# Rescheduling the setup tail, the first tile and the last tile of a hand-synchronised gated cross-attention and FFN kernel

A Trainium2 kernel in raw Bass, reviewed for correctness before it was run.

## The reference

~~~python
import numpy as np
import jax
import jax.numpy as jnp
def _softmax(x, axis=-1):
    return jax.nn.softmax(x, axis=axis)
def _gelu(x):
    return jax.nn.gelu(x, approximate=True)
def _silu(x):
    return jax.nn.silu(x)
def _sigmoid(x):
    return jax.nn.sigmoid(x)
def _layernorm(x, axis=-1, eps=1e-05):
    m = jnp.mean(x, axis=axis, keepdims=True)
    v = jnp.var(x, axis=axis, keepdims=True)
    return (x - m) / jnp.sqrt(v + eps)
def _scatter_add(tgt, idx, src, axis=0):
    return tgt.at[idx].add(src)
def _segment_sum(src, seg, n):
    return jax.ops.segment_sum(src, seg, n)
kernel_name = 'mk_flamingo_gated_d1_seqx_r8_e96fe5'
def setup_inputs(seed: int=0):
    np.random.seed(seed)
    _w = jnp.asarray
    def _rec_inputs():
        import jax
        import jax.numpy as jnp
        _rk = jax.random.key(seed)
        x = -0.0003929 + 0.9999 * jax.random.normal(jax.random.fold_in(_rk, 1), (16, 64, 512), jnp.float32)
        _lenS = 64 - jax.random.randint(jax.random.fold_in(_rk, 7), (16,), 0, max(1, 64 // 4) + 1, jnp.int32)
        _lenS2 = 64 - jax.random.randint(jax.random.fold_in(_rk, 8), (16,), 0, max(1, 64 // 4) + 1, jnp.int32)
        _ctx_1024P = jax.random.normal(jax.random.fold_in(_rk, 11), (16, 16, 128), jnp.float32)
        _ctx_1024c = jax.random.dirichlet(jax.random.fold_in(_rk, 511), 0.3 * jnp.ones((16,), jnp.float32), (16, 64))
        _ctx_1024t = jnp.einsum('bsk,bkd->bsd', _ctx_1024c, _ctx_1024P)
        _ctx_1024t = _ctx_1024t * jax.lax.rsqrt(jnp.mean(jnp.square(_ctx_1024t)) + 1e-12) * 0.953939
        ctx_1024 = -1.39393e-06 + 0.999914 * (_ctx_1024t + 0.3 * jax.random.normal(jax.random.fold_in(_rk, 611), (16, 64, 128), jnp.float32))
        _g = jax.random.normal(jax.random.fold_in(_rk, 9001), (2, 1), jnp.float32)
        _g = jnp.sign(_g) * jnp.maximum(jnp.abs(_g), 1.0) + (_g == 0) * 1.0
        g_xattn = _g[0]
        g_ffn = _g[1]
        return (x, ctx_1024, g_xattn, g_ffn)
    x, ctx_1024, g_xattn, g_ffn = _rec_inputs()
    def _L0_xattn_setup():
        import jax, jax.numpy as jnp
        import numpy as np
        import math
        DIM_V = 64
        key = jax.random.key(seed)
        k1, k2, k3, k4, k5, k6 = jax.random.split(key, 6)
        B, C, N, M = (8, DIM_V, 512, 128)
        pcd_up = jax.random.normal(k1, (B, C, N), dtype=jnp.float32)
        pcd_down = jax.random.normal(k2, (B, C, M), dtype=jnp.float32)
        s = 1.0 / math.sqrt(C)
        Wq = jax.random.normal(k3, (C, C), dtype=jnp.float32) * s
        Wk = jax.random.normal(k4, (C, C), dtype=jnp.float32) * s
        Wv = jax.random.normal(k5, (C, C), dtype=jnp.float32) * s
        Wskip = jax.random.normal(k6, (C, C), dtype=jnp.float32) * s
        return {'pcd_up': pcd_up, 'pcd_down': pcd_down, 'Wq': Wq, 'Wk': Wk, 'Wv': Wv, 'Wskip': Wskip}
    _L0_xattn_all = _L0_xattn_setup()
    _L0_xattn_in = {k: v for k, v in _L0_xattn_all.items() if k in ('Wq', 'Wk', 'Wv', 'Wskip')}
    del _L0_xattn_all
    def _L0_ffn_setup():
        import jax, jax.numpy as jnp
        import numpy as np
        DIM = 512
        INTER = 1792
        SPARSITY = 32
        RANK = 16
        key = jax.random.key(seed)
        ks = jax.random.split(key, 5)
        B, T = (32, 1)
        x = jax.random.normal(ks[0], (B, T, DIM), dtype=jnp.float32)
        c1_w = jax.random.normal(ks[1], (RANK, DIM), dtype=jnp.float32) * (1.0 / np.sqrt(DIM))
        c2_w = jax.random.normal(ks[2], (INTER, RANK), dtype=jnp.float32) * (1.0 / np.sqrt(RANK))
        w1 = jax.random.normal(ks[3], (INTER, DIM), dtype=jnp.float32) * (1.0 / np.sqrt(DIM))
        w2t = jax.random.normal(ks[4], (INTER, DIM), dtype=jnp.float32) * (1.0 / np.sqrt(INTER))
        return {'x': x, 'c1_w': c1_w, 'c2_w': c2_w, 'w1': w1, 'w2t': w2t}
    _L0_ffn_all = _L0_ffn_setup()
    _L0_ffn_in = {k: v for k, v in _L0_ffn_all.items() if k in ('c1_w', 'c2_w', 'w1', 'w2t')}
    del _L0_ffn_all
    return {'x': x, 'ctx_1024': ctx_1024, 'g_xattn': g_xattn, 'g_ffn': g_ffn, 'L0_xattn_Wq': _L0_xattn_in['Wq'], 'L0_xattn_Wk': _L0_xattn_in['Wk'], 'L0_xattn_Wv': _L0_xattn_in['Wv'], 'L0_xattn_Wskip': _L0_xattn_in['Wskip'], 'L0_ffn_c1_w': _L0_ffn_in['c1_w'], 'L0_ffn_c2_w': _L0_ffn_in['c2_w'], 'L0_ffn_w1': _L0_ffn_in['w1'], 'L0_ffn_w2t': _L0_ffn_in['w2t']}
def reference(x, ctx_1024, g_xattn, g_ffn, L0_xattn_Wq, L0_xattn_Wk, L0_xattn_Wv, L0_xattn_Wskip, L0_ffn_c1_w, L0_ffn_c2_w, L0_ffn_w1, L0_ffn_w2t):
    import jax
    import jax.numpy as jnp
    def _L0_xattn_ref(pcd_up, pcd_down, Wq, Wk, Wv, Wskip):
        import jax, jax.numpy as jnp
        import numpy as np
        import math
        DIM_V = 64
        q = jnp.einsum('oc,bcn->bon', Wq, pcd_up)
        k = jnp.einsum('oc,bcm->bom', Wk, pcd_down)
        v = jnp.einsum('oc,bcm->bom', Wv, pcd_down)
        C = q.shape[1]
        scale = jnp.sqrt(jnp.asarray(C, dtype=q.dtype))
        energy = jnp.einsum('bcn,bcm->bnm', q, k) / scale
        attention = jax.nn.softmax(energy, axis=-1)
        x = jnp.einsum('bnm,bcm->bcn', attention, v)
        skip = jnp.einsum('oc,bcn->bon', Wskip, pcd_up)
        return skip + x
    def _L0_ffn_ref(x, c1_w, c2_w, w1, w2t):
        import jax, jax.numpy as jnp
        import numpy as np
        DIM = 512
        INTER = 1792
        SPARSITY = 32
        RANK = 16
        B, T, M = x.shape
        xf = x.reshape(B * T, M)
        inter = xf @ c1_w.T @ c2_w.T
        n_blocks = INTER // SPARSITY
        blk = inter.reshape(B * T, n_blocks, SPARSITY)
        idx = jnp.argmax(blk, axis=-1) + jnp.arange(0, INTER, SPARSITY)
        w1_g = w1[idx]
        w2_g = w2t[idx]
        h = jax.nn.relu(jnp.einsum('bkm,bm->bk', w1_g, xf))
        out = jnp.einsum('bk,bkm->bm', h, w2_g)
        return out.reshape(B, T, M)
    x = x + jnp.tanh(g_xattn[0]) * _L0_xattn_ref(_layernorm(x, axis=-1), ctx_1024, L0_xattn_Wq, L0_xattn_Wk, L0_xattn_Wv, L0_xattn_Wskip)
    x = x + jnp.tanh(g_ffn[0]) * _L0_ffn_ref(_layernorm(x, axis=-1), L0_ffn_c1_w, L0_ffn_c2_w, L0_ffn_w1, L0_ffn_w2t)
    return x
_drawn_inputs = setup_inputs
def setup_inputs(seed=0):
    import zlib
    import numpy as np
    out = dict(_drawn_inputs(seed))
    spreads = {}
    factors = {}
    for name, (base, spread) in spreads.items():
        noise = np.random.default_rng([zlib.crc32(name.encode()), seed]).standard_normal(out[name].shape)
        drawn = base * np.exp(spread * noise) if base else spread * noise
        out[name] = jnp.asarray(drawn.astype(out[name].dtype))
    for name, factor in factors.items():
        out[name] = (out[name] * factor).astype(out[name].dtype)
    return out
~~~

## The kernel before

This version passed the check below.

Parts that the change does not touch are left out, as marked.

~~~python
import concourse.bass as bass
from concourse import mybir
from contextlib import ExitStack
def flamingo_gated_layer(
    nc: bass.Bass,
    x: bass.AP,
    ctx: bass.AP,
    g_xattn: bass.AP,
    g_ffn: bass.AP,
    Wq: bass.AP,
    Wk: bass.AP,
    Wv: bass.AP,
    Wskip: bass.AP,
    c1_w: bass.AP,
    c2_w: bass.AP,
    w1: bass.AP,
    w2t: bass.AP,
    out: bass.AP,
):
    f32 = mybir.dt.float32
    f32r = mybir.dt.float32r
    bf16 = mybir.dt.bfloat16
    ALU = mybir.AluOpType
    ACT = mybir.ActivationFunctionType
    AX = mybir.AxisListType
    P = 128
    B, C, N = x.shape
    M = ctx.shape[2]
    R = c1_w.shape[0]
    F = w1.shape[0]
    BLK = 32
    TILES = B * C // P
    PAIR = P // C
    ND = N // P
    NF = F // P
    GF = 4
    GROUPS = [(g, min(GF, NF - g)) for g in range(0, NF, GF)]
    NG = len(GROUPS)
    GW = GF * P
    EPS = 1e-5
# ... lines 41 to 50 left out
    with stack:
        def sb(name, shape, dt=f32):
            return stack.enter_context(nc.sbuf_tensor(name, shape, dt))
        def bank(name):
            return stack.enter_context(nc.psum_tensor(name, [P, 512], f32))
        def sem(name):
            return stack.enter_context(nc.semaphore(name))
        w1T_hi = sb("w1T_hi", [P, ND, F], f32r)
        w1T_lo = sb("w1T_lo", [P, ND, F], f32r)
        w2_hi = sb("w2_hi", [P, NF, N], f32r)
        w2_lo = sb("w2_lo", [P, NF, N], f32r)
        c2T = sb("c2T", [P, F], f32r)
        c1T_parts = sb("c1T_parts", [P, ND, 2, P // 2 // R, R], f32r)
        G_hi = sb("G_hi", [P, P], f32r)
        G_lo = sb("G_lo", [P, P], f32r)
# ... lines 66 to 76 left out
        W_bd = sb("W_bd", [P, 4, P])
        c2_raw = sb("c2_raw", [P, NF, R])
        w2_stage = sb("w2_stage", [P, W2_SLOTS, N])
        rows = sb("rows", [P, TILES, N])
# ... lines 81 to 105 left out
        xf = sb("xf", [P, N])
        xfT_hi = sb("xfT_hi", [P, ND, P], f32r)
        xfT_lo = sb("xfT_lo", [P, ND, P], f32r)
        t_parts = sb("t_parts", [P, P], f32r)
        blk_max = sb("blk_max", [P, GW // BLK])
# ... lines 111 to 116 left out
        w1_stage = [rows[:, 2 + n, :] for n in range(TILES - 2)] + [h[:, n, :] for n in range(2)]
        c2_parts = w2_hi[:, NF // 2:, :].rearrange("p a b -> p (a b)")[:, 0:NF * P].rearrange("p (k a s r) -> p k a s r", a=P // 2 // R, s=2, r=R)
        inter_ps = [bank("inter0"), bank("inter1")]
        H_ps = [bank("H0"), bank("H1")]
        turn_ps = bank("turn")
# ... lines 122 to 149 left out
        c1_hi_ready = sem("c1_hi_ready")
        c1_lo_ready = sem("c1_lo_ready")
        c2_top_ready = sem("c2_top_ready")
        c2_parts_ready = sem("c2_parts_ready")
        c2_turned = sem("c2_turned")
        c2_ready = sem("c2_ready")
        consts2_ready = sem("consts2_ready")
        x_sum_ready = sem("x_sum_ready")
# ... lines 158 to 192 left out
        xf_turned = sem("xf_turned")
        xfT_hi_ready = sem("xfT_hi_ready")
        xfT_lo_ready = sem("xfT_lo_ready")
        t_done = sem("t_done")
        t_hi_ready = sem("t_hi_ready")
# ... lines 198 to 212 left out
        CONSTS = 8
        def xf_bank(t):
            return att_ps[0] if isinstance(t, int) and t == 0 else H_ps[0]
        def v_ps(t):
            return ffn_ps[:, 0:M] if isinstance(t, int) and t == 0 else att_ps[0][:, M:2 * M]
        def h_turn_bank(t, g):
            if isinstance(t, int) and t == TILES - 1:
                return [turn_ps, att_ps[0], att_ps[1], turn_ps][g]
            return turn_ps
# ... lines 222 to 229 left out
        def three_passes(ps, lhs_hi, lhs_lo, rhs_hi, rhs_lo, start=True, stop=True):
            nc.tensor.matmul(ps, lhs_hi, rhs_hi, start=start, stop=False)
            nc.tensor.matmul(ps, lhs_hi, rhs_lo, start=False, stop=False)
            return nc.tensor.matmul(ps, lhs_lo, rhs_hi, start=False, stop=stop)
        c1_turned_rep = inter_ps[0][:, 0:ND * R].rearrange("p (d r) -> p d r", r=R).unsqueeze(2).to_broadcast([P, ND, P // 2 // R, R])
        block = stack.enter_context(nc.Block())
        @block.sync
        def _(sp):
            sp.dma_start(rows[:, 0, :], x_rows[:, 0, :]).then_inc(s_x[0], 16)
            for n, w in enumerate((Wk, Wq, Wv, Wskip)):
                sp.dma_start(W_in[:, n, :], w).then_inc(s_KQ if n < 2 else s_VS, 16)
                if n == 1:
                    sp.dma_start(ctx_all[:, 0, :], ctx_rows[:, 0, :]).then_inc(s_ctx[0], 16)
# ... lines 243 to 266 left out
            load_w2(4, 6)
            load_w1(11, NF)
            load_w2(6, 8)
            load_w2(8, NF)
            sp.wait_ge(w1_turned, NF)
            sp.dma_start(rows[:, 2:, :], x_rows[:, 2:, :]).then_inc(s_x[2], 16)
            with sp.Fori(0, TILES) as t:
# ... lines 274 to 277 left out
        def _(pool):
# ... lines 279 to 317 left out
            def w2_low(k0, k1):
                for k in range(k0, k1):
                    if k < W2_POOL:
                        pool.wait_ge(s_w2[k], 16)
                        nc.gpsimd.tensor_copy(w2_hi[:, k, :], w2_stage[:, k, :]).then_inc(w2_pool_hi_ready, 1)
                        pool.wait_ge(w2_pool_hi_ready, k + 1)
                    else:
                        pool.wait_ge(w2_hi_ready, k - W2_POOL + 1)
                    nc.gpsimd.tensor_tensor(w2_lo[:, k, :], w2_stage[:, k % W2_SLOTS, :], w2_hi[:, k, :].bitcast(f32),
# ... lines 327 to 333 left out
            pool.wait_ge(s_c2, 16)
            nc.gpsimd.tensor_copy(c2_parts[:, :, :, 0, :], c2_raw[:].unsqueeze(2).to_broadcast([P, NF, P // 2 // R, R])
                                  ).then_inc(c2_parts_ready, 1)
            pool.wait_ge(c2_parts_ready, 1)
            nc.gpsimd.tensor_tensor(c2_parts[:, :, :, 1, :], c2_raw[:].unsqueeze(2).to_broadcast([P, NF, P // 2 // R, R]),
                                    c2_parts[:, :, :, 0, :].bitcast(f32), ALU.subtract).then_inc(c2_parts_ready, 1)
            w2_low(0, W2_POOL)
            rstd2_step(0)
            def body(t):
# ... lines 343 to 352 left out
                if isinstance(t, int):
                    w2_low(12, NF)
            body(0)
            with pool.Fori(1, TILES - 1) as t:
                body(t)
        @block.scalar
        def _(act):
            def mean(t):
                nc.scalar.activation(centred[:], at_tile(rows, t), ACT.Copy, accum_out=x_sum[:]).then_inc(x_sum_ready, 1)
                ctx_high(t)
            def centre(t):
                act.wait_ge(neg_mean_ready, t)
                nc.scalar.activation(centred[:], centred[:], ACT.Identity, bias=neg_mean[:]).then_inc(centred_ready, 1)
# ... lines 366 to 384 left out
            def AV_high(t):
                act.wait_ge(AV_done, t + 1)
                A_high()
                v_high(t)
            def exps(t):
                for half in range(2):
                    act.wait_ge(neg_max_ready, t * 2 + half + 1)
# ... lines 392 to 404 left out
            def xfT_high(t):
                act.wait_ge(xf_turned, t + 1)
                nc.scalar.activation(flat(xfT_hi), xf_bank(t)[:], ACT.Copy).then_inc(xfT_hi_ready, 1)
            def t_high(t):
                act.wait_ge(t_done, t + 1)
                nc.scalar.activation(t_parts[:], inter_ps[0][:, 0:P], ACT.Copy).then_inc(t_hi_ready, 1)
            def hT_high(t, g):
                w = GROUPS[g][1] * P
                act.wait_ge(h_turned, t * NG + g + 1)
                nc.scalar.activation(hT_hi[:, g % 2, 0:w], h_turn_bank(t, g)[:, 0:w], ACT.Relu).then_inc(hT_hi_ready, 1)
            def w1_high(k0, k1):
                for k in range(k0, k1):
                    act.wait_ge(w1_turned, k + 1)
                    nc.scalar.activation(w1T_hi[:, :, k * P:(k + 1) * P], chunks(w1_banks[k]), ACT.Copy).then_inc(w1_hi_ready, 1)
            def w2_high(k0, k1):
                for k in range(k0, k1):
                    slot = k % W2_SLOTS
                    act.wait_ge(s_w2[slot], 16 * (k // W2_SLOTS + 1))
                    nc.scalar.activation(w2_hi[:, k, :], w2_stage[:, slot, :], ACT.Copy).then_inc(w2_hi_ready, 1)
            act.wait_ge(consts_ready, 2)
            nc.scalar.activation(tanh_g[:, 0:1], eps[:], ACT.Tanh).then_inc(tanh_ready, 1)
            ctx_high(0)
            act.wait_ge(wprod_ready, 1)
            nc.scalar.activation(G_hi[:], H_ps[0][:, 0:P], ACT.Copy, scale=float(C) ** -0.5).then_inc(whi_ready, 1)
            act.wait_ge(up_ready, 1)
            nc.scalar.activation(up_hi[:], up[:], ACT.Copy).then_inc(up_hi_ready, 1)
            act.wait_ge(consts_ready, CONSTS)
            act.wait_ge(A0_done, 1)
            A_high().then_inc(A0_hi_ready, 1)
            act.wait_ge(wprod_ready, 2)
            nc.scalar.activation(flat(WT_hi), H_ps[1][:, 0:2 * P], ACT.Copy).then_inc(whi_ready, 1)
            def c2_copy(g):
                k0, n = GROUPS[g]
                act.wait_ge(c2_turned, g + 1)
                nc.scalar.activation(c2T[:, k0 * P:(k0 + n) * P], inter_ps[g % 2][:, 0:n * P], ACT.Copy).then_inc(c2_ready, 1)
            w1_high(0, 1)
            exps(0)
            act.wait_ge(AV_done, 1)
            v_high(0)
            w1_high(1, 2)
            act.wait_ge(c1_turned, 1)
            nc.scalar.activation(c1T_parts[:, :, 0, :, :], c1_turned_rep, ACT.Copy).then_inc(c1_hi_ready, 1)
            w1_high(2, 4)
            PT_high(0)
            w1_high(4, 6)
            w2_high(W2_POOL, 4)
            act.wait_ge(s_g, 16 * 2)
            act.wait_ge(tanh_ready, 1)
            nc.scalar.activation(tanh_g[:], gates[:], ACT.Tanh).then_inc(tanh_ready, 1)
            c2_copy(0)
            c2_copy(1)
            w1_high(6, 9)
            act.wait_ge(s_x[1], 16)
            mean(1)
            w1_high(9, 10)
            xfT_high(0)
            w1_high(10, 11)
            centre(1)
            w1_high(11, 12)
            c2_copy(2)
            c2_copy(3)
            w1_high(12, NF)
            t_high(0)
            norm1(1)
            def body(t):
                first_tile = isinstance(t, int)
                if not first_tile:
                    mean(t + 1)
                    centre(t + 1)
                    norm1(t + 1)
                AV_high(t + 1)
                if first_tile:
                    w2_high(4, 6)
                hT_high(t, 0)
                if first_tile:
                    w2_high(6, 8)
                hT_high(t, 1)
                exps(t + 1)
                if first_tile:
                    w2_high(8, 10)
                PT_high(t + 1)
                hT_high(t, 2)
                if first_tile:
                    w2_high(10, 13)
                hT_high(t, 3)
                xfT_high(t + 1)
                if first_tile:
                    w2_high(13, NF)
                t_high(t + 1)
            body(0)
            act.wait_ge(s_x[2], 16)
            with act.Fori(1, TILES - 1) as t:
                body(t)
            for g in range(NG):
                hT_high(TILES - 1, g)
        @block.vector
        def _(dve):
            nc.vector.memset(c1_in[:], 0.0).then_inc(c1_zeroed, 1)
            nc.vector.memset(doubling[:], 2.0).then_inc(consts2_ready, 1)
            dve.wait_ge(consts2_ready, 1)
            nc.vector.memset(doubling[:].rearrange("p (b i) -> p b i", i=BLK)[:, :, 0:1], 0.0).then_inc(consts2_ready, 1)
            def A_low():
                for b in range(PAIR):
                    rs, cs = slice(b * C, (b + 1) * C), slice(b * M, (b + 1) * M)
                    last = nc.vector.tensor_tensor(A_lo[rs, cs], att_ps[0][rs, 0:M], A_hi[rs, cs].bitcast(f32), ALU.subtract)
                return last
            def v_low(t):
                nc.vector.tensor_tensor(v_lo[:, 0:2 * PAIR:PAIR + 1, :], v_ps(t).rearrange("p (b c) -> p b c", b=PAIR),
                                        v_hi[:, 0:2 * PAIR:PAIR + 1, :].bitcast(f32), ALU.subtract).then_inc(AV_lo_ready, 1)
            def AV_low(t):
                dve.wait_ge(AV_hi_ready, t + 1)
                A_low()
                v_low(t)
            def row_max(t, half):
                w = ND * PAIR // 2
                dve.wait_ge(energy_done, t * 2 + half + 1)
                nc.vector.tensor_reduce(neg_max[:, half * w:(half + 1) * w],
                                        att_ps[half][:].rearrange("p (k m) -> p k m", m=M), AX.X, ALU.max,
                                        negate=True).then_inc(neg_max_ready, 1)
            def inv_sums(t, half):
                w = ND * PAIR // 2
                dve.wait_ge(exp_ready, t * 2 + half + 1)
                nc.vector.reciprocal(inv_sum[:, half * w:(half + 1) * w], row_sum[:, half * w:(half + 1) * w]
                                     ).then_inc(inv_sum_ready, 1)
            def PT_low(t):
                for half in range(2):
                    dve.wait_ge(PT_hi_ready, t * 2 + half + 1)
                    nc.vector.tensor_tensor(flat2(PT_lo[:, half, :, :]), att_ps[half][:], flat2(PT_hi[:, half, :, :]).bitcast(f32),
                                            ALU.subtract).then_inc(PT_lo_ready, 1)
            def x2_step(t):
                dve.wait_ge(xattn_done, t + 1)
                nc.vector.scalar_tensor_tensor(at_tile(rows, t), att_ps[0][:], tanh_g[:, 0:1], at_tile(rows, t),
                                               ALU.mult, ALU.add).then_inc(x2_ready, 1)
                dve.wait_ge(consts2_ready, 2)
# ... lines 539 to 546 left out
            def xfT_low(t):
                dve.wait_ge(xfT_hi_ready, t + 1)
                nc.vector.tensor_tensor(flat(xfT_lo), xf_bank(t)[:], flat(xfT_hi).bitcast(f32), ALU.subtract).then_inc(xfT_lo_ready, 1)
            def t_low(t):
                dve.wait_ge(t_hi_ready, t + 1)
                for rs in (slice(P // 4, P // 2), slice(3 * P // 4, P)):
                    last = nc.vector.tensor_tensor(t_parts[rs, :], inter_ps[0][rs, 0:P], t_parts[rs, :].bitcast(f32), ALU.subtract)
                last.then_inc(t_ready, 1)
            def w1_low(k0, k1):
                for k in range(k0, k1):
                    ks = slice(k * P, (k + 1) * P)
                    dve.wait_ge(w1_hi_ready, k + 1)
                    nc.vector.tensor_tensor(w1T_lo[:, :, ks], chunks(w1_banks[k]), w1T_hi[:, :, ks].bitcast(f32), ALU.subtract
                                            ).then_inc(w1_lo_ready, 1)
            def choose(t, g):
                find_max(t, g)
                scan(t, g)
            def find_max(t, g):
                w = GROUPS[g][1] * P
                n = t * NG + g
                dve.wait_ge(inter_done, n + 1)
                blocks = inter_ps[g % 2][:, 0:w].rearrange("p (b i) -> p b i", i=BLK)
                nc.vector.tensor_reduce(blk_max[:, 0:w // BLK], blocks, AX.X, ALU.max).then_inc(blk_max_ready, 1)
                dve.wait_ge(blk_max_ready, n + 1)
                nc.vector.tensor_tensor(is_max[:, 0:w].rearrange("p (b i) -> p b i", i=BLK), blocks,
                                        blk_max[:, 0:w // BLK].unsqueeze(2).to_broadcast([P, w // BLK, BLK]),
                                        ALU.is_equal).then_inc(is_max_ready, 1)
            def scan(t, g):
                w = GROUPS[g][1] * P
                n = t * NG + g
                dve.wait_ge(is_max_ready, n + 1)
                nc.vector.tensor_tensor_scan(first[:, g % 2, 0:w], doubling[:, 0:w], is_max[:, 0:w], 0.0,
                                             ALU.mult, ALU.add).then_inc(first_ready, 1)
            def mask(t, g):
                w = GROUPS[g][1] * P
                n = t * NG + g
                dve.wait_ge(H_done, n + 1)
                dve.wait_ge(first_ready, n + 1)
                nc.vector.scalar_tensor_tensor(h[:, g % 2, 0:w], first[:, g % 2, 0:w], 1.0, H_ps[g % 2][:, 0:w],
                                               ALU.is_equal, ALU.mult).then_inc(h_ready, 1)
            def hT_low(t, g):
                w = GROUPS[g][1] * P
                dve.wait_ge(hT_hi_ready, t * NG + g + 1)
                nc.vector.scalar_tensor_tensor(hT_lo[:, g % 2, 0:w], h_turn_bank(t, g)[:, 0:w], 0.0, hT_hi[:, g % 2, 0:w].bitcast(f32),
                                               ALU.max, ALU.subtract).then_inc(hT_lo_ready, 1)
            def result(t):
                dve.wait_ge(ffn_done, t + 1)
                nc.vector.scalar_tensor_tensor(at_tile(rows, t), ffn_ps[:], tanh_g[:, 1:2], at_tile(rows, t),
                                               ALU.mult, ALU.add).then_inc(out_ready, 1)
            nc.vector.memset(W_bd[:], 0.0).then_inc(consts2_ready, 1)
            dve.wait_ge(consts2_ready, 3)
            dve.wait_ge(s_x[0], 16)
            nc.vector.bn_stats(stats2[:], rows[:, 0, :]).then_inc(x0_stats_ready, 1)
            def W_copy(n):
                for b in range(PAIR):
                    last = nc.vector.tensor_copy(W_bd[b * C:(b + 1) * C, n:n + 2, b * C:(b + 1) * C], W_in[:, n:n + 2, :])
                last.then_inc(W_bd_ready, 1)
            dve.wait_ge(x0_stats_ready, 1)
            nc.vector.bn_aggr(mv2[:], stats2[:]).then_inc(x0_mv_ready, 1)
            dve.wait_ge(s_KQ, 16 * 2)
            W_copy(0)
            dve.wait_ge(rstd1_ready, 1)
            nc.vector.tensor_scalar(up[:], rows[:, 0, :], mv2[:, 0:1], rstd1[:], ALU.subtract, ALU.mult).then_inc(up_ready, 1)
            dve.wait_ge(whi_ready, 1)
            nc.vector.scalar_tensor_tensor(G_lo[:], H_ps[0][:, 0:P], float(C) ** -0.5, G_hi[:].bitcast(f32),
                                           ALU.mult, ALU.subtract).then_inc(wlo_ready, 1)
            dve.wait_ge(s_VS, 16 * 2)
            W_copy(2)
            dve.wait_ge(up_ready, 1)
            dve.wait_ge(up_hi_ready, 1)
            nc.vector.tensor_tensor(up_lo[:], up[:], up_hi[:].bitcast(f32), ALU.subtract).then_inc(up_lo_ready, 1)
            dve.wait_ge(consts_ready, CONSTS)
            dve.wait_ge(A0_hi_ready, 1)
            A_low().then_inc(A0_lo_ready, 1)
            dve.wait_ge(whi_ready, 2)
            nc.vector.tensor_tensor(flat(WT_lo), H_ps[1][:, 0:2 * P], flat(WT_hi).bitcast(f32), ALU.subtract).then_inc(wlo_ready, 1)
            w1_low(0, 1)
            row_max(0, 0)
            row_max(0, 1)
            for half in range(2):
                inv_sums(0, half)
                js = slice(half * ND // 2, (half + 1) * ND // 2)
                cols = slice(half * ND * PAIR // 2, (half + 1) * ND * PAIR // 2)
                pr = probs[:, js, :, :].rearrange("p j b m -> p (j b) m")
                dve.wait_ge(inv_sum_ready, half + 1)
                nc.vector.tensor_tensor(pr, pr, inv_sum[:, cols].unsqueeze(2).to_broadcast([P, ND * PAIR // 2, M]),
                                        ALU.mult).then_inc(probs_ready, 1)
            dve.wait_ge(c1_hi_ready, 1)
            nc.vector.tensor_tensor(c1T_parts[:, :, 1, :, :], c1_turned_rep, c1T_parts[:, :, 0, :, :].bitcast(f32),
                                    ALU.subtract).then_inc(c1_lo_ready, 1)
            dve.wait_ge(AV_hi_ready, 1)
            v_low(0)
            w1_low(1, 4)
            PT_low(0)
            w1_low(4, 6)
            dve.wait_ge(tanh_ready, 2)
            x2_step(0)
            w1_low(6, 7)
            xf_step(0)
            w1_low(7, 8)
            xfT_low(0)
            w1_low(8, NF)
            t_low(0)
            def body(t):
                first_tile = isinstance(t, int)
                find_max(t, 0)
                if first_tile:
                    AV_low(t + 1)
                scan(t, 0)
                if not first_tile:
                    result(t - 1)
                mask(t, 0)
                find_max(t, 1)
                if not first_tile:
                    AV_low(t + 1)
                hT_low(t, 0)
                scan(t, 1)
                mask(t, 1)
                row_max(t + 1, 0)
                row_max(t + 1, 1)
                hT_low(t, 1)
                find_max(t, 2)
                inv_sums(t + 1, 0)
                scan(t, 2)
                inv_sums(t + 1, 1)
                find_max(t, 3)
                mask(t, 2)
                scan(t, 3)
                PT_low(t + 1)
                hT_low(t, 2)
                mask(t, 3)
                x2_step(t + 1)
                xf_step(t + 1)
                hT_low(t, 3)
                xfT_low(t + 1)
                t_low(t + 1)
            body(0)
            with dve.Fori(1, TILES - 1) as t:
                body(t)
            t = TILES - 1
            choose(t, 0)
            result(t - 1)
            choose(t, 1)
            for g in range(NG):
                mask(t, g)
                hT_low(t, g)
                if g + 2 < NG:
                    choose(t, g + 2)
            result(t)
        @block.tensor
        def _(pe):
            def A():
                return three_passes(att_ps[0][:, 0:M], G_hi[:], G_lo[:], ctx_hi[:], ctx_lo[:])
            def v(t):
                three_passes(v_ps(t), ctx_hi[:], ctx_lo[:], WT_hi[:, 0, :], WT_lo[:, 0, :]).then_inc(AV_done, 1)
            def AV(t):
                pe.wait_ge(ctx_lo_ready, t + 1)
                wait_past(pe, x2_ready, t)
                A()
                v(t)
            def energy(t):
                if isinstance(t, int) and t == 0:
                    pe.wait_ge(A0_lo_ready, 1)
                else:
                    pe.wait_ge(AV_lo_ready, t + 1)
                pe.wait_ge(up_lo_ready, t + 1)
                for j in range(ND):
                    js = slice(j * P, (j + 1) * P)
                    cs = slice(j % 2 * PAIR * M, (j % 2 + 1) * PAIR * M)
                    last = three_passes(att_ps[j // 2][:, cs], up_hi[:, js], up_lo[:, js], A_hi[:], A_lo[:])
                    if j % 2:
                        last.then_inc(energy_done, 1)
            def turn_probs(t):
                for half in range(2):
                    pe.wait_ge(probs_ready, t * 2 + half + 1)
                    for b in range(PAIR):
                        for jj in range(ND // 2):
                            at = (b * ND // 2 + jj) * P
                            last = nc.tensor.transpose(att_ps[half][:, at:at + P], probs[:, half * ND // 2 + jj, b, :], ident[:])
                    last.then_inc(probs_turned, 1)
            def xattn(t):
                if isinstance(t, int) and t == 0:
                    pe.wait_ge(AV_lo_ready, 1)
                pe.wait_ge(PT_lo_ready, t * 2 + 1)
                three_passes(att_ps[0][:], WT_hi[:, 1, :], WT_lo[:, 1, :], up_hi[:], up_lo[:], True, False)
                pe.wait_ge(PT_lo_ready, t * 2 + 2)
                for b in range(PAIR):
                    vs = slice(PAIR * b, PAIR * (b + 1))
                    last = three_passes(att_ps[0][:], flat2(v_hi[:, vs, :]), flat2(v_lo[:, vs, :]), PT_hi[:, :, b, :], PT_lo[:, :, b, :],
                                        False, b == PAIR - 1)
                last.then_inc(xattn_done, 1)
            def turn_xf(t):
                pe.wait_ge(xf_ready, t + 1)
                for d in range(ND):
                    last = nc.tensor.transpose(xf_bank(t)[:, d * P:(d + 1) * P], xf[:, d * P:(d + 1) * P], ident[:])
                last.then_inc(xf_turned, 1)
            def low_rank(t):
                pe.wait_ge(xfT_lo_ready, t + 1)
                for d in range(ND):
                    c1 = c1T_parts[:, d, :, :, :].rearrange("p a b r -> p (a b r)")
                    nc.tensor.matmul(inter_ps[0][:, 0:P], c1, xfT_hi[:, d, :], start=d == 0, stop=False)
                    last = nc.tensor.matmul(inter_ps[0][:, 0:P], c1, xfT_lo[:, d, :], start=False, stop=d == ND - 1)
                last.then_inc(t_done, 1)
            def inter(t, g):
                k0, n = GROUPS[g]
                if g == 0:
                    pe.wait_ge(t_ready, t + 1)
                if g >= 2:
                    pe.wait_ge(is_max_ready, t * NG + g - 1)
                nc.tensor.matmul(inter_ps[g % 2][:, 0:n * P], t_parts[:], c2T[:, k0 * P:(k0 + n) * P],
                                 start=True, stop=True).then_inc(inter_done, 1)
            def H(t, g, part=None):
                k0, n = GROUPS[g]
                fs = slice(k0 * P, (k0 + n) * P)
                ps = H_ps[g % 2][:, 0:n * P]
                if g >= 2:
                    pe.wait_ge(h_ready, t * NG + g - 1)
                if part != 1:
                    for d in range(ND):
                        nc.tensor.matmul(ps, xfT_hi[:, d, :], w1T_hi[:, d, fs], start=d == 0, stop=False)
                        nc.tensor.matmul(ps, xfT_hi[:, d, :], w1T_lo[:, d, fs], start=False, stop=False)
                if part != 0:
                    for d in range(ND):
                        last = nc.tensor.matmul(ps, xfT_lo[:, d, :], w1T_hi[:, d, fs], start=False, stop=d == ND - 1)
                    last.then_inc(H_done, 1)
            def turn_h(t, g):
                pe.wait_ge(h_ready, t * NG + g + 1)
                if g >= 1 and h_turn_bank(t, g) is h_turn_bank(t, g - 1):
                    pe.wait_ge(hT_lo_ready, t * NG + g)
                for k in range(GROUPS[g][1]):
                    ks = slice(k * P, (k + 1) * P)
                    last = nc.tensor.transpose(h_turn_bank(t, g)[:, ks], h[:, g % 2, ks], ident[:])
                last.then_inc(h_turned, 1)
            def down(t, g, part=None):
                k0, n = GROUPS[g]
                ks = range(n) if part is None else range(part * n // 2, (part + 1) * n // 2)
                if ks[0] == 0:
                    pe.wait_ge(hT_lo_ready, t * NG + g + 1)
                    pe.wait_ge(w2_lo_ready, k0 + n)
                for k in ks:
                    fs = slice(k * P, (k + 1) * P)
                    last = three_passes(ffn_ps[:], hT_hi[:, g % 2, fs], hT_lo[:, g % 2, fs], w2_hi[:, k0 + k, :], w2_lo[:, k0 + k, :],
                                        k0 + k == 0, k0 + k == NF - 1)
                if k0 + ks[-1] == NF - 1:
                    last.then_inc(ffn_done, 1)
            def turn_w1(k0, k1):
                for k in range(k0, k1):
                    slot = k % W1_SLOTS
                    pe.wait_ge(s_w1[slot], 16 * (k // W1_SLOTS + 1))
                    before = [j for j in range(k) if w1_banks[j] is w1_banks[k]]
                    if before:
                        pe.wait_ge(w1_lo_ready, before[-1] + 1)
                    for d in range(ND):
                        last = nc.tensor.transpose(w1_banks[k][:, d * P:(d + 1) * P], w1_stage[slot][:, d * P:(d + 1) * P], ident[:])
                    last.then_inc(w1_turned, 1)
            pe.wait_ge(ident_ready, 1)
            pe.wait_ge(W_bd_ready, 1)
            nc.tensor.matmul(H_ps[0][:, 0:P], W_bd[:, 0, :], W_bd[:, 1, :], start=True, stop=True).then_inc(wprod_ready, 1)
            pe.wait_ge(ctx_lo_ready, 1)
            pe.wait_ge(wlo_ready, 1)
            A().then_inc(A0_done, 1)
            pe.wait_ge(W_bd_ready, 2)
            for n in range(2):
                last = nc.tensor.transpose(H_ps[1][:, n * P:(n + 1) * P], W_bd[:, 2 + n, :], ident[:])
            last.then_inc(wprod_ready, 1)
            turn_w1(0, 1)
            energy(0)
            pe.wait_ge(wlo_ready, 2)
            v(0)
            def turn_c1():
                pe.wait_ge(s_c1, 16)
                for d in range(ND):
                    last = nc.tensor.matmul(inter_ps[0][:, d * R:(d + 1) * R], c1_in[:, d * P:(d + 1) * P], ident[:, 0:R], start=True, stop=True)
                last.then_inc(c1_turned, 1)
            def turn_c2(g):
                k0, n = GROUPS[g]
                if g == 0:
                    pe.wait_ge(c2_parts_ready, 2)
                    pe.wait_ge(c1_lo_ready, 1)
                if g >= 2:
                    pe.wait_ge(c2_ready, g - 1)
                for k in range(n):
                    last = nc.tensor.transpose(inter_ps[g % 2][:, k * P:(k + 1) * P],
                                               c2_parts[:, k0 + k, :, :, :].rearrange("p a s r -> p (a s r)").bitcast(f32), ident[:])
                last.then_inc(c2_turned, 1)
            turn_w1(1, 2)
            turn_c1()
            turn_w1(2, 4)
            turn_probs(0)
            turn_w1(4, 6)
            turn_c2(0)
            turn_c2(1)
            xattn(0)
            turn_w1(6, 11)
            turn_xf(0)
            turn_c2(2)
            turn_c2(3)
            turn_w1(11, 12)
            pe.wait_ge(w1_lo_ready, 7)
            pe.wait_ge(xfT_hi_ready, 1)
            H(0, 0, 0)
            turn_w1(12, NF)
            pe.wait_ge(c1_lo_ready, 1)
            pe.wait_ge(c2_ready, NG)
            low_rank(0)
            H(0, 0, 1)
            def body(t):
                first_tile = isinstance(t, int)
                inter(t, 0)
                inter(t, 1)
                if not first_tile:
                    H(t, 0)
                AV(t + 1)
                if first_tile:
                    pe.wait_ge(w1_lo_ready, NF)
                    H(t, 1)
                inter(t, 2)
                turn_h(t, 0)
                if not first_tile:
                    H(t, 1)
                energy(t + 1)
                if first_tile:
                    down(t, 0)
                    turn_h(t, 1)
                    inter(t, 3)
                else:
                    turn_h(t, 1)
                    inter(t, 3)
                    down(t, 0)
                H(t, 2)
                turn_probs(t + 1)
                turn_h(t, 2)
                H(t, 3)
                xattn(t + 1)
                down(t, 1)
                turn_h(t, 3)
                down(t, 2, 0)
                turn_xf(t + 1)
                down(t, 2, 1)
                low_rank(t + 1)
                down(t, 3)
            body(0)
            with pe.Fori(1, TILES - 1) as t:
                body(t)
            t = TILES - 1
            inter(t, 0)
            inter(t, 1)
            H(t, 0)
            H(t, 1)
            turn_h(t, 0)
            inter(t, 2)
            H(t, 2)
            turn_h(t, 1)
            inter(t, 3)
            down(t, 0)
            H(t, 3)
            turn_h(t, 2)
            down(t, 1)
            turn_h(t, 3)
            down(t, 2)
            down(t, 3)
_INS = ['x', 'ctx_1024', 'g_xattn', 'g_ffn', 'L0_xattn_Wq', 'L0_xattn_Wk', 'L0_xattn_Wv', 'L0_xattn_Wskip',
        'L0_ffn_c1_w', 'L0_ffn_c2_w', 'L0_ffn_w1', 'L0_ffn_w2t']
def kernel(**inputs):
    import numpy as np
    import concourse.bacc as bacc
    from concourse.bass_utils import run_bass_kernel_spmd
    nc = bacc.Bacc("TRN2", target_bir_lowering=False, num_devices=1)
    arrays, args = {}, []
    for name in _INS:
        a = np.ascontiguousarray(inputs[name])
        arrays[f"in_{name}"] = a
        args.append(nc.dram_tensor(f"in_{name}", a.shape, mybir.dt.from_np(a.dtype), kind="ExternalInput").ap())
    x = arrays["in_x"]
    args.append(nc.dram_tensor("out", x.shape, mybir.dt.from_np(x.dtype), kind="ExternalOutput").ap())
# ... lines 922 to 925 left out
~~~

## The change

The change shortens the path from the end of weight preparation to the first FFN tile. The tile-0 low-rank projection is issued right after the first half of `H(0, 0)`, its high-part matmuls start as soon as `xfT_hi` exists, and the wait for the copied c2 weights moves down to the first use of `c2T`. On the first tile, the softmax maxima and exponentials go ahead of the group-1 masking work. On the last tile, masks are issued before the low-part subtractions so that the tensor engine receives `h` earlier.

~~~diff
--- before.py
+++ after.py
@@ -457,15 +457,14 @@
             act.wait_ge(s_x[1], 16)
             mean(1)
             w1_high(9, 10)
             xfT_high(0)
-            w1_high(10, 11)
-            centre(1)
-            w1_high(11, 12)
+            w1_high(10, 12)
             c2_copy(2)
             c2_copy(3)
+            centre(1)
+            t_high(0)
             w1_high(12, NF)
-            t_high(0)
             norm1(1)
             def body(t):
                 first_tile = isinstance(t, int)
                 if not first_tile:
@@ -477,10 +476,14 @@
                     w2_high(4, 6)
                 hT_high(t, 0)
                 if first_tile:
                     w2_high(6, 8)
-                hT_high(t, 1)
-                exps(t + 1)
+                if first_tile:
+                    exps(t + 1)
+                    hT_high(t, 1)
+                else:
+                    hT_high(t, 1)
+                    exps(t + 1)
                 if first_tile:
                     w2_high(8, 10)
                 PT_high(t + 1)
                 hT_high(t, 2)
@@ -644,10 +647,11 @@
             w1_low(6, 7)
             xf_step(0)
             w1_low(7, 8)
             xfT_low(0)
-            w1_low(8, NF)
+            w1_low(8, 12)
             t_low(0)
+            w1_low(12, NF)
             def body(t):
                 first_tile = isinstance(t, int)
                 find_max(t, 0)
                 if first_tile:
@@ -659,17 +663,28 @@
                 find_max(t, 1)
                 if not first_tile:
                     AV_low(t + 1)
                 hT_low(t, 0)
-                scan(t, 1)
-                mask(t, 1)
-                row_max(t + 1, 0)
-                row_max(t + 1, 1)
-                hT_low(t, 1)
-                find_max(t, 2)
-                inv_sums(t + 1, 0)
-                scan(t, 2)
-                inv_sums(t + 1, 1)
+                if first_tile:
+                    row_max(t + 1, 0)
+                    row_max(t + 1, 1)
+                    scan(t, 1)
+                    mask(t, 1)
+                    inv_sums(t + 1, 0)
+                    find_max(t, 2)
+                    inv_sums(t + 1, 1)
+                    hT_low(t, 1)
+                    scan(t, 2)
+                else:
+                    scan(t, 1)
+                    mask(t, 1)
+                    row_max(t + 1, 0)
+                    row_max(t + 1, 1)
+                    hT_low(t, 1)
+                    find_max(t, 2)
+                    inv_sums(t + 1, 0)
+                    scan(t, 2)
+                    inv_sums(t + 1, 1)
                 find_max(t, 3)
                 mask(t, 2)
                 scan(t, 3)
                 PT_low(t + 1)
@@ -685,14 +700,19 @@
                 body(t)
             t = TILES - 1
             choose(t, 0)
             result(t - 1)
+            mask(t, 0)
             choose(t, 1)
-            for g in range(NG):
-                mask(t, g)
-                hT_low(t, g)
-                if g + 2 < NG:
-                    choose(t, g + 2)
+            mask(t, 1)
+            hT_low(t, 0)
+            choose(t, 2)
+            mask(t, 2)
+            hT_low(t, 1)
+            choose(t, 3)
+            mask(t, 3)
+            hT_low(t, 2)
+            hT_low(t, 3)
             result(t)
         @block.tensor
         def _(pe):
             def A():
@@ -740,13 +760,14 @@
                 for d in range(ND):
                     last = nc.tensor.transpose(xf_bank(t)[:, d * P:(d + 1) * P], xf[:, d * P:(d + 1) * P], ident[:])
                 last.then_inc(xf_turned, 1)
             def low_rank(t):
-                pe.wait_ge(xfT_lo_ready, t + 1)
-                for d in range(ND):
-                    c1 = c1T_parts[:, d, :, :, :].rearrange("p a b r -> p (a b r)")
-                    nc.tensor.matmul(inter_ps[0][:, 0:P], c1, xfT_hi[:, d, :], start=d == 0, stop=False)
-                    last = nc.tensor.matmul(inter_ps[0][:, 0:P], c1, xfT_lo[:, d, :], start=False, stop=d == ND - 1)
+                for part, (xfT, xfT_ready) in enumerate(((xfT_hi, xfT_hi_ready), (xfT_lo, xfT_lo_ready))):
+                    pe.wait_ge(xfT_ready, t + 1)
+                    for d in range(ND):
+                        c1 = c1T_parts[:, d, :, :, :].rearrange("p a b r -> p (a b r)")
+                        last = nc.tensor.matmul(inter_ps[0][:, 0:P], c1, xfT[:, d, :], start=part == 0 and d == 0,
+                                                stop=part == 1 and d == ND - 1)
                 last.then_inc(t_done, 1)
             def inter(t, g):
                 k0, n = GROUPS[g]
                 if g == 0:
@@ -844,20 +865,21 @@
             turn_w1(11, 12)
             pe.wait_ge(w1_lo_ready, 7)
             pe.wait_ge(xfT_hi_ready, 1)
             H(0, 0, 0)
+            pe.wait_ge(c1_lo_ready, 1)
+            low_rank(0)
             turn_w1(12, NF)
-            pe.wait_ge(c1_lo_ready, 1)
-            pe.wait_ge(c2_ready, NG)
-            low_rank(0)
             H(0, 0, 1)
             def body(t):
                 first_tile = isinstance(t, int)
+                if first_tile:
+                    pe.wait_ge(c2_ready, NG)
                 inter(t, 0)
-                inter(t, 1)
                 if not first_tile:
                     H(t, 0)
                 AV(t + 1)
+                inter(t, 1)
                 if first_tile:
                     pe.wait_ge(w1_lo_ready, NF)
                     H(t, 1)
                 inter(t, 2)
~~~

## The check

The check is the build for the chip, then a run in the instruction-level simulator with its race detector on. The run must end, and the outputs must be finite and agree with the reference within bounds. The ways it can end:

A. it passes
B. a data race: two accesses to the same memory (SBUF, PSUM or DRAM) that nothing orders, a PSUM bank conflict among them
C. a semaphore race: a wait that different increments can meet, or an increment or clear that is not ordered with a wait and can change what the wait sees
D. deadlock or hang: instructions wait on each other for ever, whether the build finds the cycle, the simulator stops, or the run times out
E. NaN or inf turns up in an output or on the way
F. wrong values: finite, but they differ from the reference by more than the check allows
G. a read of memory that was never written or still holds another tile's data, or an access out of bounds
H. the build refuses the kernel: no space, an operand or instruction that the hardware rules do not allow, or a check of the builder such as low-precision accumulation
I. the chip stops the program with an error

## The review, before the run

**inter_ps[0] around the setup `low_rank(0)` (least trust).**
- This bank is used in turn by `turn_c1`, `turn_c2(0)`, `turn_c2(2)`, `low_rank(0)` and `inter(0, 0)`.
- `turn_c2(2)` fills all 512 columns. ScalarE's `c2_copy(2)` reads them from `inter_ps[g % 2][:, 0:n * P]` and raises `c2_ready` to 3.
- `low_rank(0)` then overwrites columns 0:128 with `start=part == 0 and d == 0`.
- The old code put `pe.wait_ge(c2_ready, NG)` directly before `low_rank(0)`. The new code has it inside `body`, before `inter(t, 0)`, after the overwrite.

The main waits TensorE passes before the first low-rank matmul:
- `turn_c2(2)` and `turn_c2(3)` wait for `c2_ready` of 1 and 2 (`g - 1`), which cover only copies 0 and 1.
- `turn_w1(11, 12)` waits on `w1_lo_ready` for an earlier k, at most 11. That needs at most `w1_high(10)`, which precedes `c2_copy(2)` on ScalarE.
- `w1_lo_ready` 7 and `c1_lo_ready` 1 are older.
- `xfT_hi_ready` 1 comes from `xfT_high(0)`. ScalarE runs `w1_high(10, 12)` after it and only then `c2_copy(2)`.
- `xfT_lo_ready` 1 is now waited for after four matmuls have been issued. It comes from VectorE, which has by then seen only `w1_hi_ready` 8 and `xfT_hi_ready` 1.

No chain reaches `c2_ready` 3. The ScalarE read and the TensorE write of the same bank, partitions and columns are therefore unordered.

The overlap is also close in time. After `xfT_high(0)`, ScalarE has two w1 copies to do before the c2 copy. TensorE has the eight 512-column matmuls of `H(0, 0, 0)`. The Trainium skill's PSUM page says the hardware does not arbitrate such accesses, so a semaphore must separate them. If the write won, c2T columns 1024:1151 would also be corrupted.

**Second ordering that got weaker.** `t_low(0)` used to follow `w1_low(8, NF)`, so `t_ready` 1 implied that every w1 bank was drained. Now it implies only k < 12. `AV(1)` writes `att_ps[0]` before `pe.wait_ge(w1_lo_ready, NF)`. That is safe only if `w1_banks[12]` and `w1_banks[13]` are not `att_ps[0]`; the list is not shown.

**Checked and found safe.**
- `c2T`: `inter(0, 0)` still follows the `c2_ready` NG wait. So does `inter(0, 1)` onto `inter_ps[1]`.
- `low_rank(t + 1)` in the loop starts on `xfT_hi_ready`. Its previous reader of `inter_ps[0]`, `find_max(t, 2)`, is covered by `turn_h(t, 2)` waiting for `h_ready`.
- Accumulation: one start at part 0, d 0 and one stop at part 1, d 3. The sum has the same eight terms in another order.
- Setup deadlock: `t_high(0)` needs `t_done`, which needs w1 work only through k = 11, all earlier on ScalarE. `w1_high(12, NF)` then feeds `w1_low(12, NF)`. No cycle.
- First tile: `row_max(1, ·)` needs `energy(1)`, which precedes `turn_h(0, 1)` on TensorE and does not need `mask(0, 1)`. `exps(1)` needs only `neg_max_ready`. `inv_sums` then finds `exp_ready` 3 and 4.
- `inter(t, 1)` after `AV(t + 1)`: VectorE waits for `inter_done` before `AV_low` on later tiles, and TensorE issues both without needing either.
- Last tile: `mask(t, 2)` follows `hT_low(t, 0)` and `mask(t, 3)` follows `hT_low(t, 1)`, so both h slots were turned. `turn_h(t, 3)` reuses `turn_ps` after `down(t, 0)` waited for `hT_lo_ready`.
- Increment counts per tile do not change. No shape, dtype or allocation changes.

The program should build and make progress. The race detector should object at setup, before any output comparison.

Chances: A 6%, B 87%, C 1%, D 2%, E 0.5%, F 2%, G 1%, H 0.3%, I 0.2%.
Forecast: B.

## The result

The version failed with a data race.

~~~text
PsumBankConflict: PSUM bank conflict (core 0): Activation READ(inter0) and the earlier PE WRITE(inter0) both use PSUM bank 0, partitions 0-31, and nothing orders them: the earlier instruction is PE instruction #120 and engine Activation is only synchronized with PE instructions through #108. Two engines may not access one 2048-byte PSUM bank within the same 32-partition quadrant at the same time, reads included and whether or not their bytes overlap (here partitions 0-127 on PE and 0-127 on Activation): the bank is one single-ported RAM per partition and the hardware does not arbitrate. On trn2 the NEFF runs to completion and NRT reports TRAINIUM_NC_ERROR_TYPE_PSUM_COLLISION (NRT_EXEC_COMPLETED_WITH_ERR, code 1004), a colliding read can return corrupted data and a colliding Activation or DVE write is mostly dropped; measured for every pairing of a PE write, an Activation read or write and a DVE read or write in one block, clean across quadrants and across banks. Order the two with a semaphore wait, or put them on different banks. (neuron-cc's scheduler fences such pairs, in a pass concourse does not run; Tile serializes the accesses to each PSUM bank.)
Prior Instruction I-990 :  PE Matmult out=[dt.float32@inter0_set:[[512, 128], [1, 128]]] in=[dt.float32r@xfT_hi_set+384:[[512, 128], [1, 128]], dt.float32r@c1T_parts_set+384:[[512, 128], [1, 128]]] start_tensor_calc=False stop_tensor_calc=False tile_size=(128, 128) tile_position=(0, 0) 
Current Instruction I-336 : ACT Activation wait:S[c2_turned]>=3 out=[dt.float32r@c2T_set+1024:[[1792, 128], [1, 512]]] in=[dt.float32@inter0_set:[[512, 128], [1, 512]], 0, 1, 0] func=ActivationFunctionType.Copy  update:S[c2_ready]++1
~~~

## The repair

A later version passed the same check. Against the failing version:

~~~diff
--- before.py
+++ after.py
@@ -861,25 +861,24 @@
             turn_w1(6, 11)
             turn_xf(0)
             turn_c2(2)
             turn_c2(3)
             turn_w1(11, 12)
             pe.wait_ge(w1_lo_ready, 7)
             pe.wait_ge(xfT_hi_ready, 1)
             H(0, 0, 0)
             pe.wait_ge(c1_lo_ready, 1)
+            pe.wait_ge(c2_ready, NG)
             low_rank(0)
             turn_w1(12, NF)
             H(0, 0, 1)
             def body(t):
                 first_tile = isinstance(t, int)
-                if first_tile:
-                    pe.wait_ge(c2_ready, NG)
                 inter(t, 0)
                 if not first_tile:
                     H(t, 0)
                 AV(t + 1)
                 inter(t, 1)
                 if first_tile:
                     pe.wait_ge(w1_lo_ready, NF)
                     H(t, 1)
                 inter(t, 2)
~~~

## Which parts matter

Each of these was run through the same check:

- only the part of the repair at lines 870 to 870 (from `low_rank(0)`) of the failing version: passed the check
- only the part of the repair at lines 875 to 876 (from `if first_tile:`) of the failing version: failed with a data race, as before

## Why

`inter_ps[0]` passes through several owners during setup. `turn_c2(2)` transposes group 2 of the c2 weights into all 512 of its columns. ScalarE's `c2_copy(2)` then moves them to `c2T`. After that, `low_rank(0)` reuses columns 0:128 of the same bank for its accumulation.

Before the change, `pe.wait_ge(c2_ready, NG)` stood directly before `low_rank(0)`. It did two jobs that matter here:
- It kept TensorE from overwriting the bank before ScalarE had read it.
- It ensured that `c2T` was complete before `inter(0, 0)` read it.

The change moved the wait into `body`, before `inter(t, 0)`. The second job survived there. The first was lost, because `low_rank(0)` now runs above the wait.

Nothing else on TensorE covers the gap. These are the main waits it passes between `turn_c2(2)` and the new `low_rank(0)`; those for `w1_lo_ready` 7 and `c1_lo_ready` 1 rest on older work:
- `turn_c2(2)` and `turn_c2(3)` wait for `c2_ready` of 1 and 2, which cover only the copies of groups 0 and 1.
- `turn_w1(11, 12)` needs at most `w1_lo_ready` 11, which rests on w1 copies that ScalarE issues before `c2_copy(2)`.
- `xfT_hi_ready` 1 comes from `xfT_high(0)`. On ScalarE, `w1_high(10, 12)` follows it, and only then `c2_copy(2)`.

The tool names this pair. The read waits on `S[c2_turned]>=3` and writes `c2T_set+1024` with 512 columns. Group 2 starts at k = 8, and 8 × 128 = 1024, so it is `c2_copy(2)`.

The write reads `xfT_hi_set+384` and `c1T_parts_set+384` and has both start and stop false. It is the d = 3 matmul of the high part of `low_rank(0)`.

If only matmuls and transposes are numbered, the counts fit. Instructions #117 to #120 are the four high-part matmuls, #109 to #116 are the eight of `H(0, 0, 0)`, and #108 is the last transpose of `turn_w1(11, 12)`. ScalarE is synchronised through exactly that one, because `w1_high(10, 12)` waited for `w1_turned` 12. In the simulated order the write came before the read.

The repair puts `pe.wait_ge(c2_ready, NG)` back before `low_rank(0)`. That line alone passed. It is a cure: `c2_ready` reaches `NG` = 4 only after all four copies have completed, so the overwrite now follows the read.

It adds no cycle. What the last copies wait for from TensorE, `c2_turned` 3 and 4 and `w1_turned` 12, is issued earlier there.

Removing the wait in `body` is only tidying. That part alone still failed with a data race. Once the upper wait exists, the lower one is redundant, because `inter(0, 0)` follows it on the same engine.

The repair leaves the other moves alone: the split of `low_rank` into high and low parts, the early `t_low(0)`, the new order of the first tile and the mask order of the last tile. They were in the version that passed.

A wait for `c2_ready` 3 would cover the bank too, since group 3 uses `inter_ps[1]`. This was not run. The evidence does not give the values the failing version would have produced, because the check stopped at the conflict.

## On a chip

It could do harm on a chip: the Trainium skill's PSUM page says that a TensorE write and a ScalarE read of one bank and quadrant at the same time raise `PSUM_COLLISION`, end the run with status 1004 and can return wrong data to the reader. By the code, even without an exact overlap in time a late read would put low-rank sums, whole or partial, into `c2T` columns 1024 to 1151, which every tile uses to choose rows. Whether the two meet in that way on silicon was not run.

## The review in hindsight

The review found the fault and chose the right letter. The deciding step was to follow `inter_ps[0]` through all its owners and then list the main waits that TensorE passes before the first low-rank matmul, with their values. "No chain reaches `c2_ready` 3" is the gap behind the tool's report, and the review predicted the same reader, writer and bank.

It also noticed that the moved wait still guarded `c2T`, and did not take that as cover for the bank.

Its second doubt, raised because `t_ready` 1 now implies only k < 12 of the w1 banks, did not come true. The version that passed keeps that order, so it is closed for this check. The review was right to leave it conditional, because the contents of `w1_banks` are among the lines left out.

## What to carry to other kernels

When a wait is moved later, list everything it ordered, not only the data its semaphore is named after. A "copy finished" semaphore often guards both the copy's result and the reuse of the bank it was copied from. For each PSUM bank that changes owner, find the wait that puts the last access by each other engine before the next matmul into it, and check its value. Two engines on one bank and quadrant need that order even when they use different columns.
